# A change to a kernel

A Trainium2 kernel in raw Bass. Each change is traced through the code before it is run; then its result is given, and at the end why.

## The inputs

From the reference program:

~~~python
kernel_name = 'mk_gps_d1_gnn_r8_bf3e38'
~~~

The reference program's inputs, by name, type and shape:

~~~text
x: float32 [1250, 768]
src: int32 [21250]
dst: int32 [21250]
L0_gnn_norm_g: float32 [768]
L0_gnn_norm_b: float32 [768]
L0_gnn_W1: float32 [768, 768]
L0_gnn_a_src1: float32 [4, 192]
L0_gnn_a_dst1: float32 [4, 192]
L0_gnn_b1: float32 [768]
L0_gnn_W2: float32 [768, 192]
L0_gnn_a_src2: float32 [2, 96]
L0_gnn_a_dst2: float32 [2, 96]
L0_gnn_b2: float32 [192]
L0_gnn_Wu: float32 [960, 768]
L0_gnn_bu: float32 [768]
L0_mix_qkv_w: float32 [768, 2304]
L0_mix_qkv_b: float32 [2304]
L0_mix_proj_w: float32 [768, 768]
L0_mix_proj_b: float32 [768]
L0_mix_fc1_w: float32 [768, 3072]
L0_mix_fc1_b: float32 [3072]
L0_mix_fc2_w: float32 [3072, 768]
L0_mix_fc2_b: float32 [768]
L0_mix_ln1_w: float32 [768]
L0_mix_ln1_b: float32 [768]
L0_mix_ln2_w: float32 [768]
L0_mix_ln2_b: float32 [768]
L0_ffn_router_w: float32 [4, 768]
L0_ffn_router_b: float32 [4]
L0_ffn_w1: float32 [4, 768, 1536]
L0_ffn_b1: float32 [4, 1536]
L0_ffn_w2: float32 [4, 1536, 768]
L0_ffn_b2: float32 [4, 768]
L0_ffn_ln_g: float32 [768]
L0_ffn_ln_b: float32 [768]
~~~

## The kernel

This version passes the check below. Parts that the changes do not touch are left out, as marked.

~~~python
from contextlib import ExitStack
import concourse.bass as bass
from concourse import mybir
N = 1250
D = 768
TP = 125
NT = N // TP
NP = NT // 2
CH = 418
NCH = 3
NF = CH * NCH
P = 128
KT = D // P
E = 21250
EPAIR = 2 * TP
NEP = E // EPAIR
H1, C1 = 4, 192
H2, C2 = 2, 96
# ... lines 19 to 34 left out
ds = bass.ds
class Chain:
    def __init__(self, eng, sem):
        self.eng, self.sem, self.n, self.links = eng, sem, 0, 0
# ... lines 39 to 50 left out
    VC[_name] = _c
    _c += _k
NV = _c
NV1 = sum(k for _, k in VROWS)
# ... lines 55 to 61 stand in the diff
WSTAGES = [("W1", KT), ("W2", 2), ("WuT", KT), ("WuB", KT), ("KV", 2 * KT), ("Q", KT), ("PROJ", KT),
           ("MLP", MLP_GROUPS * 2 * KT), ("EXP", TOPK * EXP_GROUPS * 2 * KT)]
WBASE = {}
_n = 0
for _name, _k in WSTAGES:
    WBASE[_name] = _n // 2
    _n += _k
WTOTAL = _n
def gps_layer(nc, A, out):
    ctx = ExitStack()
    with ctx:
        sems = {}
        shared = {}
        def share(kind, tags, counts):
            for name, per_tag in counts.items():
                before = 0
# ... lines 78 to 84 stand in the diff
                                          for k in ("up", "dn", "lo") for s in range(2)})
        share("ln", ("lna", "lnb", "lnl", "lnx", "lnf"), {"st": (NT,) * 5, "ag": (NT,) * 5, "ve": (1, 2, 1, 1, 1),
                                                          "sd": (1,) * 5, "rs": (1, 2, 1, 1, 1)})
        share("gat", ("g1", "g2"), {"S": (2, 2), "S_tr": (2, 2), "srow": (2, 2), "r_out": (32, 32), "ssb": (16 * H1, 0),
# ... lines 89 to 95 left out
        def follow(kind, *parts):
            before = 0
            for name, k in parts:
                shared[name] = (kind, before)
                before += k
# ... lines 101 to 114 stand in the diff
            name = shared.get(name, (name, 0))[0]
            if name not in sems:
                sems[name] = ctx.enter_context(nc.semaphore(name))
            return sems[name]
        def at(name, value):
            name, before = shared.get(name, (name, 0))
            return sem(name), value + (before + 1 if name in LOOPED else before)
        def sb(name, shape, dt, stack=ctx):
            return stack.enter_context(nc.sbuf_tensor(name, shape, dt))
        def dram(name, shape, dt):
            return nc.dram_tensor(name, shape, dt, kind="Internal").ap()
        xn_d = dram("xn_d", (NT, TP, D), fp32)
# ... lines 127 to 132 left out
        madd_d = dram("madd_d", (NT, TP, N), bf16)
# ... lines 134 to 136 left out
        ident = sb("ident", [P, P], fp32)
# ... lines 138 to 146 left out
        rs = sb("rs", [TP, 2, NT], fp32)
        nm = sb("nm", [TP, 2, NT], fp32)
# ... lines 149 to 151 left out
        MU = sb("MU", [TP, NT, 4], fp32)
        Dc = sb("Dc", [TP, NT, 8], fp32)
        mus = sb("mus", [TP, 2, 4], fp32)
# ... lines 155 to 164 left out
        w_hi = [sb(f"w_hi{s}", [P, KT, P], f32r) for s in range(2)]
        w_lo = [sb(f"w_lo{s}", [P, KT, P], f32r) for s in range(2)]
        t0 = [sb(f"t0_{s}", [P, NF], fp32) for s in range(2)]
        Y = sb("Y", [P, KT, NF], fp32)
# ... lines 169 to 187 left out
        XA = area([("X_hi", [P, KT, NF], f32r), ("X_lo", [P, KT, NF], f32r)],
# ... lines 189 to 198 left out
        XC = area([("H_hi", [P, KT, NF], f32r), ("H_lo", [P, KT, NF], f32r)],
                  [("TOK", [TP, NT, D], fp32)] + [(f"xh{s}", [TP, D], fp32) for s in range(2)]
                  + [(f"ft{s}", [P, KT, TP], fp32) for s in range(2)]
                  + [(f"ad{s}", [TP, 2, D], fp32) for s in range(2)],
                  [("Db0", [TP, 2, N], fp32), ("Db1", [TP, 2, N], fp32), ("U0", [P, NF], fp32),
                   ("U1", [P, NF], fp32), ("R", [P, NF], fp32), ("Ph0", [TP, NF], f32r), ("Ph1", [TP, NF], f32r),
# ... lines 205 to 211 stand in the diff
                  [("e2_0", [TP, N], fp32), ("e2_1", [TP, N], fp32), ("pp0", [TP, N], fp32), ("pp1", [TP, N], fp32)],
                  [("ssb", [TP, 4, N], fp32)],
                  [("O2h", [C2, H2, NF], f32r), ("O2l", [C2, H2, NF], f32r)],
                  [("k_tok", [TP, NT, P], fp32), ("v_tok", [TP, NT, P + 2], fp32), ("kT", [P, NF], fp32), ("vT", [P, NF], fp32)],
                  [("m1", [P, NF], fp32), ("m2", [P, NF], fp32), ("m3", [P, NF], fp32)])
        acc = [ctx.enter_context(nc.psum_tensor(f"acc{s}", [P, NCH, 512], fp32)) for s in range(2)]
        aux = ctx.enter_context(nc.psum_tensor("aux", [P, 2, 512], fp32))
        X_hi, X_lo, H_hi, H_lo = XA["X_hi"], XA["X_lo"], XC["H_hi"], XC["H_lo"]
        TOK = XC["TOK"]
        def accf(s, parts=P):
            return acc[s][0:parts, :, 0:CH]
        def f3(ap):
            return ap.rearrange("p (c n) -> p c n", c=NCH)
        def vcol(name, k, parts=P):
            if isinstance(k, int):
                return V[0:parts, VC[name] + k:VC[name] + k + 1]
            return V[0:parts, ds(k + VC[name], 1)]
        block = ctx.enter_context(nc.Block())
        @block.sync
        def _(sp):
            r = 0
            for name, k in VROWS:
                sp.dma_start(t0[0][r:r + k, 0:P], A[name].rearrange("(r p) -> r p", p=P)).then_inc(sem("v_in"), 16)
# ... lines 235 to 239 left out
            sp.dma_start(t0[0][0:2, 2 * P:2 * P + C2], A["gnn_b2"].rearrange("(r p) -> r p", p=C2)).then_inc(sem("v_in"), 16)
            for v, name in enumerate(("src", "dst")):
                sp.dma_start(XA["ei"][:, v, :], A[name].rearrange("(r e) -> r e", e=EPAIR)).then_inc(sem("e_in"), 16)
            for i in range(NT):
                sp.dma_start(TOK[:, i, :], x_t[i]).then_inc(sem("x_in"), 16)
            sp.dma_start(rb[:], A["ffn_router_b"].rearrange("(a n) -> a n", a=1)).then_inc(sem("rb_in"), 16)
            sp.wait_ge(*at("ln0_xn", NT))
            sp.dma_start(xn_d.rearrange("i t d -> t i d"), TOK[:]).then_inc(sem("xn_out"), 16)
            with sp.Fori(0, NP) as i:
                for s in range(2):
                    sp.wait_ge(*at(f"c_madd{s}", i + 1))
                    sp.dma_start(madd_d[ds(2 * i + s, 1)].rearrange("a t n -> (a t) n"),
                                 XA[f"madds{s}"][:, 0:N]).then_inc(sem(f"madd_out{s}"), 16)
# ... lines 253 to 256 left out
            def wload(stage, k, s, src):
                if not (isinstance(k, int) and k == 0):
                    sp.wait_ge(*at(f"w_split{s}", k))
                kp, kt, n = src.shape
# ... lines 261 to 274 stand in the diff
                else:
# ... lines 276 to 286 stand in the diff
                                 rows[:, h, :].partition_broadcast(TP)).then_inc(sem(f"g{g}_ssb"), 16)
# ... lines 288 to 300 stand in the diff
                    for s in range(2):
                        sp.wait_ge(*at(f"ct_out{s}", 16 * NP))
                def db_load(h, ps):
                    for v in range(2):
                        sp.dma_start(XC[f"Db{ps}"][:, v, :].rearrange("t (i u) -> t i u", u=TP),
                                     rows[:, 4 * v + h, :].partition_broadcast(TP)).then_inc(sem(f"g{g}_db{ps}"), 16)
# ... lines 307 to 313 left out
                def he_load(h):
                    if g == 1:
# ... lines 316 to 318 left out
                        sp.dma_start(XA[f"he_raw{h % 2}"][:, :, o:o + C], hv[:, :, h * C:(h + 1) * C]).then_inc(sem(f"g1_he{h % 2}"), 16)
                    else:
                        sp.dma_start(XA["he_raw0"][:, :, h * P:h * P + C], hv[:, :, h * C:(h + 1) * C]).then_inc(sem("g2_he0"), 16)
# ... lines 322 to 332 left out
            for s in range(2):
                wload("W2", WBASE["W2"], s, wcols(A["gnn_W2"], s * C2, C2))
            attention_loads(2, H2, C2, h2_d, A["gnn_a_dst2"], A["gnn_a_src2"])
            def reload(tag, src, after):
                for s_, v_ in after:
# ... lines 338 to 347 stand in the diff
            with sp.Fori(0, KT) as i:
                for s in range(2):
                    wload("KV", WBASE["KV"] + i, s, wcols(A["mix_qkv_w"], (i + (1 + s) * KT) * P))
            gemm_weights("Q", A["mix_qkv_w"][:, 0:D])
            gemm_weights("PROJ", A["mix_proj_w"])
            def addend_loads(tag, srcs, after):
                for s_, v_ in after:
                    sp.wait_ge(*at(s_, v_))
# ... lines 356 to 360 left out
            def xstore(tag, dst):
                for s in range(2):
                    sp.wait_ge(*at(f"{tag}_add{s}", NP))
                sp.dma_start(dst.rearrange("i t d -> t i d"), TOK[:]).then_inc(sem(f"{tag}_tok_out"), 16)
# ... lines 365 to 367 left out
            sp.dma_start(Y[:], gnn_d).then_inc(sem("gnn_back"), 16)
# ... lines 369 to 406 left out
        def _(pe):
# ... lines 408 to 415 left out
            def gemm(s, k, rhs_hi, rhs_lo, a, kt=KT, kp=P, mp=P, ready=None):
                pe.wait_ge(*at(f"w_split{s}", k + 1))
                for kk in range(kt):
                    if ready is not None:
                        pe.wait_ge(*ready(kk))
                    for n, (w, r) in enumerate(((w_hi, rhs_hi), (w_hi, rhs_lo), (w_lo, rhs_hi))):
                        for c in range(NCH):
                            last = nc.tensor.matmul(acc[a][0:mp, c, 0:CH], w[s][0:kp, kk, 0:mp],
                                                    r[0:kp, kk, c * CH:(c + 1) * CH],
                                                    start=(kk == 0 and n == 0), stop=(kk == kt - 1 and n == 2))
                last.then_inc(sem(f"w_done{s}"), 1)
# ... lines 427 to 453 left out
            with pe.Fori(0, NP) as i:
                for s in range(2):
                    t = 2 * i + s
                    pairs = pe.value_load(bnd[0:1, ds(t + NT, 1)], min_val=1, max_val=NEP)
# ... lines 458 to 473 left out
                for s in range(2):
                    pe.wait_ge(*at(f"c_sb{s}", i + 1))
                    for q, (a, b) in enumerate(((0, 4), (4, 8), (8, 10))):
                        bank = (3 * s + q) % 2
                        pe.wait_ge(*at("c_tc", 6 * i + 3 * s + q - (1 if 3 * s + q else 0)))
                        for j in range(a, b):
                            last = nc.tensor.transpose(aux[0:TP, bank, (j - a) * P:(j - a) * P + TP],
                                                       t0[s][0:TP, j * TP:(j + 1) * TP], ident[0:TP, 0:TP])
                        last.then_inc(sem("c_tr"), 1)
            def to_features(tag, frees):
                for f in frees:
# ... lines 485 to 495 stand in the diff
                    pe.wait_ge(*f)
                with pe.Fori(0, NP) as i:
                    for s in range(2):
# ... lines 499 to 547 left out
            for h in range(H1):
                hi, lo = XA[f"he_hi{h % 2}"], XA[f"he_lo{h % 2}"]
# ... lines 550 to 552 left out
            pe.wait_ge(*at("g1_x", KT))
            pe.wait_ge(*at("g1_u", H1))
            pe.wait_ge(*at("g1_o", 3 * H1))
            for s in range(2):
                gemm(s, WBASE["W2"], X_hi, X_lo, s, mp=C2)
            for s in range(2):
                pe.wait_ge(*at(f"w2_y{s}", 1))
# ... lines 560 to 579 stand in the diff
                    pe.wait_ge(*at(f"wut_y{s}", 3))
                    pe.wait_ge(*at(f"wub_y{s}", i))
                    gemm(s, WBASE["WuB"] + i, XD["O2h"], XD["O2l"], s, kt=H2, kp=C2)
            to_features("m", [at("wub_y0", 3), at("wub_y1", 3)])
# ... lines 584 to 687 left out
        def _(pool):
# ... lines 689 to 726 left out
            with pool.Fori(0, NP) as i:
                for s in range(2):
                    pool.wait_ge(*at(f"c_sb{s}", i + 1))
                    pool.wait_ge(*at(f"madd_out{s}", 16 * i))
                    pool.sem_inc(sem("pool_go"), 1)
                    nc.gpsimd.tensor_scalar(XA[f"madds{s}"][:, 0:N], t0[s][0:TP, 0:N], 0.0, -BIG,
                                            ALU.is_equal, ALU.mult).then_inc(sem(f"c_madd{s}"), 1)
            def wsplit(s, k, kp=P, kt=KT, n=P):
                raw, hi, lo = (w[s][0:kp, 0:kt, 0:n] for w in (w_raw, w_hi, w_lo))
                pool.wait_ge(*at(f"w_in{s}", 16 * (k + 1)))
                pool.wait_ge(*at(f"w_done{s}", k))
                pool.sem_inc(sem("pool_go"), 1)
                nc.gpsimd.tensor_copy(hi, raw).then_inc(sem(f"w_hi{s}"), 1)
                pool.wait_ge(*at(f"w_hi{s}", k + 1))
                nc.gpsimd.tensor_tensor(lo, raw, hi.bitcast(fp32), ALU.subtract).then_inc(sem(f"w_split{s}"), 1)
            def wsplits(stage, pairs=3, extra=0, **kw):
# ... lines 743 to 763 stand in the diff
                    s = t % 2
                    if keep:
                        pool.wait_ge(*at(f"{tag}_ev{s}", t // 2 + 1))
                        nc.gpsimd.tensor_copy(Y[:, :, t * TP:(t + 1) * TP], XC[f"ft{s}"][:]).then_inc(sem(f"{tag}_y{s}"), 1)
                    if t + 2 < NT:
                        xh(t + 2)
            to_features("g", 0, [("lnb_rs", 2), ("c_acc0", NP), ("c_acc1", NP), ("c_tc", 3 * NT), ("c_madd0", NP), ("c_madd1", NP),
                                 ("madd_out0", 16 * NP), ("madd_out1", 16 * NP), ("ct_out0", 16 * NP), ("ct_out1", 16 * NP)], pads=True)
            wsplits("W1")
# ... lines 773 to 778 stand in the diff
                nc.gpsimd.memset(XC["R"][:], 0.0).then_inc(sem(f"g{g}_R0"), 1)
                if g == 1:
                    nc.gpsimd.memset(XA["he_raw0"][:, :, C:2 * P], 1.0)
# ... lines 782 to 786 left out
                def split(h):
                    ps = h % 2 if g == 1 else 0
                    pool.wait_ge(*at(f"g{g}_hh", h + 1))
                    nc.gpsimd.tensor_tensor(XA[f"he_lo{ps}"][:], XA[f"he_raw{ps}"][:], XA[f"he_hi{ps}"][:].bitcast(fp32),
                                            ALU.subtract).then_inc(sem(f"g{g}_hs"), 1)
# ... lines 792 to 803 left out
            def stage_y(tag, frees):
                for s_, v_ in frees:
                    pool.wait_ge(*at(s_, v_))
                with pool.Fori(0, NP) as i:
                    for s in range(2):
                        pool.wait_ge(*at(f"{tag}_yt{s}", i))
                        nc.gpsimd.tensor_copy(XC[f"ft{s}"][:], Y[:, :, ds((2 * i + s) * TP, TP)]).then_inc(sem(f"{tag}_ys{s}"), 1)
# ... lines 811 to 821 stand in the diff
            wsplits("KV", KT)
            pool.wait_ge(*at("kv_h", 7 * KT))
            with pool.Fori(0, 3) as i:
                for s in range(2):
# ... lines 826 to 830 left out
                    nc.gpsimd.tensor_tensor(XD["kvf"][:, 1, :], KVf[:, ds(m, 1), P:P + 1].rearrange("p a n -> p (a n)").broadcast_to([P, P]),
                                            bdiag[:], ALU.mult).then_inc(sem("q_mf"), 1)
                    pool.wait_ge(*at("q_mf", m + 1))
                    pool.sem_inc(sem("pool_go"), 1)
                    nc.gpsimd.tensor_copy(XD[f"m_h{s}"][:], XD["kvf"][:]).then_inc(sem("q_mh"), 1)
                    pool.wait_ge(*at("q_mh", m + 1))
                    nc.gpsimd.tensor_tensor(XD[f"m_l{s}"][:], XD["kvf"][:], XD[f"m_h{s}"][:].bitcast(fp32), ALU.subtract).then_inc(sem("q_mat"), 1)
# ... lines 838 to 849 left out
        def _(act):
            A_ = nc.scalar.activation
# ... lines 852 to 859 left out
            A_(V[0:C2, VC["gnn_b2"]:VC["gnn_b2"] + 2], aux[0:C2, 0, 2 * P:2 * P + 2], ACT.Copy).then_inc(sem("v_cp"), 1)
            ln_root("lna", 1)
            act.wait_ge(*at("lna_rs", 1))
            with act.Fori(0, NT) as i:
                A_(TOK[:, ds(i, 1), :], TOK[:, ds(i, 1), :], ACT.Identity, scale=rs[:, 0, ds(i, 1)],
                   bias=nm[:, 0, ds(i, 1)]).then_inc(sem("ln0_xn"), 1)
            ln_root("lnb", 2)
            with act.Fori(0, NP) as i:
                for s in range(2):
                    act.wait_ge(*at(f"c_acc{s}", i + 1))
                    act.wait_ge(*at(f"c_madd{s}", i))
                    A_(f3(t0[s][0:TP, :]), accf(s, TP), ACT.Copy).then_inc(sem(f"c_sb{s}"), 1)
                for s in range(2):
                    for q, (a, b) in enumerate(((0, 4), (4, 8), (8, 10))):
# ... lines 874 to 876 left out
                        A_(XA[f"ctb{s}"][:, a:b, :],
                           aux[0:TP, (3 * s + q) % 2, 0:(b - a) * P].rearrange("p (j n) -> p j n", n=P)[:, :, 0:TP],
                           ACT.Copy).then_inc(sem("c_tc"), 1)
            def to_features(tag, g, b, frees=(), keep=False):
                for s_, v_ in frees:
                    act.wait_ge(*at(s_, v_))
                with act.Fori(0, NP) as i:
                    for s in range(2):
                        act.wait_ge(*at(f"{tag}_tr{s}", i + 1))
                        act.wait_ge(*at(f"{tag}_lo{s}", i))
# ... lines 887 to 893 stand in the diff
            with act.Fori(0, 3) as i:
                for s in range(2):
# ... lines 896 to 907 stand in the diff
                    act.wait_ge(*at(f"g{g}_he{ps}", 16 * (h // 2 + 1) if g == 1 else 32))
                    A_(XA[f"he_hi{ps}"][:], XA[f"he_raw{ps}"][:], ACT.Copy).then_inc(sem(f"g{g}_hh"), 1)
                def weights(h, i):
                    n = i + NP * h
                    for s in range(2):
                        act.wait_ge(*at(f"g{g}_a{s}", n + 1))
                        act.wait_ge(*at(f"g{g}_p{s}", n))
                        A_(t0[s][0:TP, 0:N], XD[f"e2_{s}"][:], ACT.Exp,
                           bias=S2[:, ds(2 * i + s, 1), h:h + 1].rearrange("p a b -> p (a b)")).then_inc(sem(f"g{g}_e{s}"), 1)
                    for s in range(2):
                        act.wait_ge(*at(f"g{g}_p{s}", n + 1))
                        act.wait_ge(*at(f"g{g}_pu{s}", n))
                        A_(XC[f"Ph{s}"][:, 0:N], XD[f"pp{s}"][:], ACT.Copy).then_inc(sem(f"g{g}_ph{s}"), 1)
                def sums(h):
# ... lines 922 to 925 left out
                    if g == 1:
                        A_(f3(XC["U0"][:]), accf(0), ACT.Copy)
                        A_(f3(XC["U1"][:]), accf(1), ACT.Copy).then_inc(sem("g1_u"), 1)
                    else:
                        A_(f3(XC[f"U{h}"][:]), accf(h), ACT.Copy).then_inc(sem("g2_u"), 1)
                high(0)
                for h in range(H):
# ... lines 933 to 935 left out
                        sums(h - 1)
                    if h + 1 < H and g == 1:
                        high(h + 1)
# ... lines 939 to 944 stand in the diff
                A_(X_hi[:, m, :], Y[:, m, :], ACT.Identity, bias=vcol("gnn_b1", m)).then_inc(sem("g1_xh"), 1)
# ... lines 946 to 965 stand in the diff
                act.wait_ge(*at(done, m))
                A_(f3(t0[0][:]), accf(0), ACT.Exp, bias=vcol("mix_qkv_b", bias))
                A_(f3(t0[1][:]), accf(0), ACT.Relu, bias=vcol("mix_qkv_b", bias)).then_inc(sem(ready), 1)
# ... lines 969 to 976 left out
            def up(tag, wb, groups, func, bias):
                with act.Fori(0, groups) as g:
                    with act.Fori(0, 3) as i:
                        for s in range(2):
                            act.wait_ge(*at(f"w_done{s}", wb + 6 * g + i + 1))
# ... lines 982 to 992 left out
            for e in range(TOPK):
                er = act.value_load(rti[0:1, e:e + 1], min_val=0, max_val=EXP - 1)
                args = (f"e{e}", WBASE["EXP"] + 6 * EXP_GROUPS * e, EXP_GROUPS)
                bias = lambda m: vcol("ffn_b1", er * (2 * KT) + m)
# ... lines 997 to 1005 left out
            with act.Fori(0, NP) as i:
                for s in range(2):
                    act.wait_ge(*at(f"f_out{s}", 16 * i))
                    A_(XC[f"xh{s}"][:], TOK[:, ds(2 * i + s, 1), :].rearrange("p a n -> p (a n)"), ACT.Identity,
                       scale=rs[:, 0, ds(2 * i + s, 1)], bias=nm[:, 0, ds(2 * i + s, 1)]).then_inc(sem(f"f_n{s}"), 1)
        @block.vector
        def _(dve):
# ... lines 1013 to 1071 left out
            with dve.Fori(0, NT) as t:
                p0 = dve.value_load(bnd[0:1, ds(t, 1)], min_val=0, max_val=NEP - 1)
                pairs = dve.value_load(bnd[0:1, ds(t + NT, 1)], min_val=1, max_val=NEP)
# ... lines 1075 to 1082 left out
            def split_tiles(tag, frees=(), pool_sum=False):
                for s_, v_ in frees:
                    dve.wait_ge(*at(s_, v_))
                with dve.Fori(0, NP) as i:
# ... lines 1087 to 1093 stand in the diff
                        dve.wait_ge(*at(f"{tag}_hi{s}", i + 1))
                        v.tensor_tensor(X_lo[:, :, ds(t * TP, TP)], ft[:], X_hi[:, :, ds(t * TP, TP)].bitcast(fp32),
# ... lines 1096 to 1102 stand in the diff
                        v.tensor_copy(HT[:, a:b, ds(col, width)],
                                      aux[0:TP, (bank0 + q) % 2, 0:(b - a) * P].rearrange("p (t n) -> p t n", n=P)[:, :, 0:width]
                                      ).then_inc(sem(f"g{g}_h"), 1)
                with dve.Fori(0, blocks // 2) as i:
# ... lines 1107 to 1109 left out
                dve.wait_ge(*at(f"g{g}_ab", 32))
                with dve.Fori(0, NT) as i:
                    dve.wait_ge(*at(f"g{g}_s", i))
# ... lines 1113 to 1138 stand in the diff
                dve.wait_ge(*at(f"g{g}_S", 1))
                v.tensor_tensor(Sd[:], S[:], S2[:], ALU.subtract)
                ch.link(v.tensor_tensor(Dc[:, :, 0:H], MU[:, :, 0:H], dst, ALU.add))
# ... lines 1142 to 1144 left out
                v.tensor_tensor(Dc[:, :, 4:4 + H], dst2, MU[:, :, 0:H], ALU.subtract).then_inc(sem(f"g{g}_S"), 1)
            def head_weights(g, H):
# ... lines 1147 to 1149 left out
                def weights(h, a, b):
                    with dve.Fori(a, b) as i:
                        n = i + NP * h
                        for s in range(2):
                            dve.wait_ge(*at(f"g{g}_e{s}", n))
                            v.scalar_tensor_tensor(out=XD[f"e2_{s}"][:], in0=XC[f"Db{h % 2}"][:, 0, :],
                                                   scalar=Sd[:, ds(2 * i + s, 1), h:h + 1].rearrange("p a b -> p (a b)"),
                                                   in1=XC[f"Db{h % 2}"][:, 1, :], op0=ALU.add, op1=ALU.max).then_inc(sem(f"g{g}_a{s}"), 1)
                        for s in range(2):
# ... lines 1159 to 1161 left out
                            v.scalar_tensor_tensor(out=XD[f"pp{s}"][:], in0=t0[s][0:TP, 0:N], scalar=1.0, in1=XC[f"CT{s}"][:],
                                                   op0=ALU.min, op1=ALU.mult).then_inc(sem(f"g{g}_p{s}"), 1)
                def norm(h):
                    dve.wait_ge(*at(f"g{g}_u", h + 1))
                    if g == 1:
                        rows, U = (slice(64, 128), "U1") if h % 2 == 0 else (slice(0, 64), "U0")
# ... lines 1168 to 1170 left out
                    else:
                        rows, U = slice(96, 128), f"U{h}"
                        parts = [(slice(0, 96), f"U{h}", h)]
                    if h:
                        dve.wait_ge(*at(f"g{g}_nb", 3 * h))
                    v.reciprocal(R[rows, 0:N], XC[U][rows, 0:N]).then_inc(sem(f"g{g}_R"), 1)
                    for c in range(NCH):
# ... lines 1178 to 1184 stand in the diff
                    weights(h, 0, 2)
                    if h:
                        norm(h - 1)
# ... lines 1188 to 1205 stand in the diff
                for s in range(2):
                    dve.wait_ge(*at(f"w_done{s}", WBASE["WuB"] + i + 1))
# ... lines 1208 to 1214 stand in the diff
                    dve.wait_ge(*at("kv_tr", tr))
                v.scalar_tensor_tensor(out=XD["kT"][:], in0=t0[0][:], scalar=1.0, in1=t0[1][:],
                                       op0=ALU.min, op1=ALU.add).then_inc(sem("kv_kT"), 1)
            def vT_part(m, tr):
                dve.wait_ge(*at("w_done1", WBASE["KV"] + 1 + m))
                if tr is not None:
                    dve.wait_ge(*at("kv_tr", tr))
                v.tensor_scalar(f3(XD["vT"][:]), accf(1), vcol("mix_qkv_b", m + 2 * KT), None, ALU.add).then_inc(sem("kv_vT"), 1)
            def tok_part(name, first):
                for q, (a, b) in enumerate(GROUPS):
                    dve.wait_ge(*at("kv_tr", first + q + 1))
                    v.tensor_copy(XD[name][:, a:b, 0:P],
                                  aux[0:TP, q % 2, 0:(b - a) * P].rearrange("p (t n) -> p t n", n=P)).then_inc(sem("kv_h"), 1)
# ... lines 1228 to 1231 left out
            dve.wait_ge(*at("kv_ones", 1))
# ... lines 1233 to 1356 left out
            with dve.Fori(0, NP) as i:
                for s in range(2):
                    xh = XC[f"xh{s}"][:]
# ... lines 1360 to 1383 left out
~~~

## The check

Each version is built for the chip and then run in the instruction-level simulator with its race detector on. The run must end, and the outputs must be finite and agree with the reference within bounds. A version can fail by a data race, a semaphore race, a deadlock, NaN or inf, wrong values, a read of memory that it has not written, or a refusal by the build. The simulator fills memory that was never written with NaN and refuses most reads of bytes that still belong to an earlier tile.

## Change 1, to the kernel above

~~~diff
--- before.py
+++ after.py
@@ -55,7 +55,7 @@
 NV2 = sum(k for _, k in VROWS2)
 BY_SLOT = """act_tile block_out c_acc c_madd ct_out dve_half f_o gat_ct gat_e gat_lo gat_mad gat_mu gat_mx gat_p
 gat_ph gat_pu mlp_dn mlp_lo mlp_up oh oh_used q_num t2_aa tf_ev tf_lo tf_tr tf_xh tile_out tt_ad tt_add
-tt_ys tt_yt w_done w_hi w_in w_split x_y""".split()
+tt_ys tt_yt u_in w_done w_hi w_in w_split x_y""".split()
 SINGLE = """c_tc c_tr e0_mish e1_mish f_x2 gat_R gat_h gat_hs gat_o gat_s gat_tr gat_u kv_h kv_kT kv_ka kv_tr kv_vT
 ln0_xn q_a q_ah q_att q_den q_hi q_lo q_mat q_mf q_mh q_mul q_rec q_s""".split()
 LOOPED = SINGLE + [name + slot for name in BY_SLOT for slot in "01"]
@@ -78,7 +78,8 @@
                 for tag, k in zip(tags, per_tag):
                     shared[f"{tag}_{name}"] = (f"{kind}_{name}", before)
                     before += k
-        share("tf", "gumlx", {f"{k}{s}": (NP,) * 5 for k in ("xh", "tr", "ev", "lo") for s in range(2)})
+        share("tf", "gumlx", {f"{k}{s}": (NP,) * 5 for k in ("tr", "ev", "lo") for s in range(2)}
+              | {f"xh{s}": (NP, 0, NP, NP, NP) for s in range(2)})
         share("tt", ("t1", "t2", "t3"), {f"{k}{s}": (NP,) * 3 for k in ("ys", "yt", "add") for s in range(2)}
               | {f"ad{s}": (16 * NP, 32 * NP, 0) for s in range(2)})
         share("mlp", ("ml", "e0", "e1"), {f"{k}{s}": (3 * MLP_GROUPS, 3 * EXP_GROUPS, 3 * EXP_GROUPS)
@@ -101,14 +102,14 @@
         follow("pe_once", ("v_tr", 1), ("e_tr", 1), ("e_bb", 1), ("e_row", 1), ("r_log", 1), ("r_gb", 1))
         follow("dve_once", ("e_f", 2), ("e_cmm", 2), ("e_ec", 1), ("e_bc", 1), ("bnd", 1), ("r_pool", 1), ("r_idx", 1),
                ("r_d", 1), ("r_gates", 1))
-        follow("pool_once", ("g_pad", 1), ("u_pad", 1), ("kv_ones", 1))
-        follow("load", ("x_in", 16 * NT), ("u_tok", 16 * NT), ("m_tok", 16 * NT), ("gnn_back", 16), ("gb_in", 48))
+        follow("pool_once", ("g_pad", 1), ("u_pad", 1), ("m_pad", 1), ("kv_ones", 1))
+        follow("load", ("x_in", 16 * NT), ("m_tok", 16 * NT), ("gnn_back", 16), ("gb_in", 48))
         follow("store", ("xn_out", 16), ("gnn_out", 16), ("t1_tok_out", 16), ("t2_tok_out", 16))
         for s in range(2):
             follow(f"block_out{s}", (f"w1_y{s}", 3), (f"w2_y{s}", 1), (f"wut_y{s}", 3), (f"wub_y{s}", 3), (f"pj_y{s}", 3))
             follow(f"act_tile{s}", (f"c_sb{s}", NP), (f"f_n{s}", NP))
             follow(f"tile_out{s}", (f"madd_out{s}", 16 * NP), (f"f_out{s}", 16 * NP))
-            follow(f"dve_half{s}", (f"g_hi{s}", NP), (f"g1_a{s}", NP * H1), (f"g2_a{s}", NP * H2), (f"u_hi{s}", NP),
+            follow(f"dve_half{s}", (f"g_hi{s}", NP), (f"g1_a{s}", NP * H1), (f"u_hi{s}", NP), (f"g2_a{s}", NP * H2),
                    (f"m_hi{s}", NP), (f"l_hi{s}", NP), (f"ml_hi{s}", 3 * MLP_GROUPS), (f"x_hi{s}", NP),
                    (f"e0_hi{s}", 3 * EXP_GROUPS), (f"e1_hi{s}", 3 * EXP_GROUPS), (f"f_m{s}", NP))
         def sem(name):
@@ -205,7 +206,10 @@
                    ("Pl0", [TP, NF], f32r), ("Pl1", [TP, NF], f32r), ("CT0", [TP, N], u16), ("CT1", [TP, N], u16)],
                   [("HT", [TP, NT, D], fp32), ("ab", [TP, 2, D], fp32),
                    ("pr", [TP, 8, C1], fp32), ("srow", [80, TP], fp32),
-                   ("mad0", [TP, N], bf16), ("mad1", [TP, N], bf16), ("trash", [TP, 4, N], bf16)])
+                   ("mad0", [TP, N], bf16), ("mad1", [TP, N], bf16), ("trash", [TP, 4, N], bf16)],
+                  [("HT2", [TP, NT, H2 * C2], fp32), ("ab2", [TP, 2, H2 * C2], fp32), ("pr2", [TP, 2 * H2, C2], fp32),
+                   ("srow2", [80, TP], fp32), ("trash2", [TP, H2, N], bf16), ("mads2", [TP, NT, N], bf16)]
+                  + [(f"uxh{s}", [TP, D], fp32) for s in range(2)] + [(f"uft{s}", [P, KT, TP], fp32) for s in range(2)])
         XD = area([("q_hi", [P, NF], f32r), ("q_lo", [P, NF], f32r), ("rden", [P, NF], fp32)]
                   + [(f"m_{b}{s}", [P, 2, P], f32r) for b in ("h", "l") for s in range(2)]
                   + [("kvf", [P, 2, P], fp32)],
@@ -261,14 +265,14 @@
                 sp.dma_start(w_raw[s][0:kp, 0:kt, 0:n], src).then_inc(sem(f"w_in{s}"), 16)
             def wcols(W, c, n=P, kp=P):
                 return W.rearrange("(k p) n -> p k n", p=kp)[:, :, ds(c, n)]
-            def gemm_weights(stage, W, n=P, kp=P, pairs=3):
-                with sp.Fori(0, pairs) as i:
+            def gemm_weights(stage, W, n=P, kp=P, pairs=(0, 3)):
+                with sp.Fori(*pairs) as i:
                     for s in range(2):
                         wload(stage, WBASE[stage] + i, s, wcols(W, (2 * i + s) * n, n, kp))
             gemm_weights("W1", A["gnn_W1"])
             def attention_loads(g, H, C, h_d, adst, asrc):
                 W = H * C
-                ab = XC["ab"]
+                HT, ab, srow = ((XC[k + ("2" if g == 2 else "")]) for k in ("HT", "ab", "srow"))
                 if g == 1:
                     for s in range(2):
                         sp.wait_ge(*at(f"g_lo{s}", NP))
@@ -276,11 +280,17 @@
                     sp.wait_ge(*at("g1_o", 3 * H1))
                 for v, a in enumerate((asrc, adst)):
                     sp.dma_start(ab[:, v, 0:W], a.rearrange("h c -> (h c)").partition_broadcast(TP)).then_inc(sem(f"g{g}_ab"), 16)
+                if g == 2:
+                    sp.dma_start(XC["mads2"][:], madd_d.rearrange("j t n -> t j n")).then_inc(sem("g2_mad0"), 16)
+                    sp.wait_ge(*at("xn_out", 16))
+                    for s in range(2):
+                        sp.dma_start(XC[f"uxh{s}"][:], xn_d[s]).then_inc(sem(f"u_in{s}"), 16)
+                    gemm_weights("WuT", A["gnn_Wu"][0:D, :], pairs=(0, 1))
                 sp.wait_ge(*at(f"g{g}_h", (3 * KT if g == 1 else 3 * H2)))
-                sp.dma_start(h_d.rearrange("i t d -> t i d"), XC["HT"][:, :, 0:W]).then_inc(sem(f"g{g}_h_out"), 16)
+                sp.dma_start(h_d.rearrange("i t d -> t i d"), HT[:, :, 0:W]).then_inc(sem(f"g{g}_h_out"), 16)
                 rows = row_d[2 * (g - 1)]
                 sp.wait_ge(*at(f"g{g}_srow", 1))
-                sp.dma_start(rows.rearrange("i c t -> (i c) t"), XC["srow"][:]).then_inc(sem(f"g{g}_r_out"), 16)
+                sp.dma_start(rows.rearrange("i c t -> (i c) t"), srow[:]).then_inc(sem(f"g{g}_r_out"), 16)
                 sp.wait_ge(*at(f"g{g}_r_out", 16))
                 for h in range(H):
                     sp.dma_start(XD["ssb"][:, h, :].rearrange("t (i u) -> t i u", u=TP),
@@ -288,13 +298,19 @@
                 if g == 1:
                     for s in range(2):
                         sp.wait_ge(*at(f"madd_out{s}", 16 * NP))
-                with sp.Fori(0, NP) as i:
-                    for s in range(2):
-                        sp.wait_ge(*at(f"g{g}_mx{s}", i))
-                        sp.dma_start(XC[f"mad{s}"][:], madd_d[ds(2 * i + s, 1)].rearrange("a t n -> (a t) n")).then_inc(sem(f"g{g}_mad{s}"), 16)
+                    with sp.Fori(0, NP) as i:
+                        for s in range(2):
+                            sp.wait_ge(*at(f"g{g}_mx{s}", i))
+                            sp.dma_start(XC[f"mad{s}"][:], madd_d[ds(2 * i + s, 1)].rearrange("a t n -> (a t) n")).then_inc(sem(f"g{g}_mad{s}"), 16)
+                else:
+                    with sp.Fori(1, NP) as i:
+                        for s in range(2):
+                            sp.wait_ge(*at(f"u_tr{s}", i))
+                            sp.dma_start(XC[f"uxh{s}"][:], xn_d[ds(2 * i + s, 1)].rearrange("a t d -> (a t) d")).then_inc(sem(f"u_in{s}"), 16)
+                    gemm_weights("WuT", A["gnn_Wu"][0:D, :], pairs=(1, 3))
                 rows = row_d[2 * (g - 1) + 1]
                 sp.wait_ge(*at(f"g{g}_srow", 2))
-                sp.dma_start(rows.rearrange("i c t -> (i c) t"), XC["srow"][:]).then_inc(sem(f"g{g}_r_out"), 16)
+                sp.dma_start(rows.rearrange("i c t -> (i c) t"), srow[:]).then_inc(sem(f"g{g}_r_out"), 16)
                 sp.wait_ge(*at(f"g{g}_r_out", 32))
                 sp.wait_ge(*at(f"g{g}_h_out", 16))
                 if g == 1:
@@ -338,10 +354,8 @@
                     sp.wait_ge(*at(s_, v_))
                 for i in range(NT):
                     sp.dma_start(TOK[:, i, :], src[i]).then_inc(sem(f"{tag}_tok"), 16)
-            reload("u", xn_d, [("g2_o", 3 * H2), ("xn_out", 16)])
-            gemm_weights("WuT", A["gnn_Wu"][0:D, :])
             gemm_weights("WuB", A["gnn_Wu"][D:D + H2 * C2, :], kp=C2)
-            reload("m", xn_d, [("u_lo0", NP), ("u_lo1", NP)])
+            reload("m", xn_d, [("g2_x", H2)])
             sp.wait_ge(*at("wub_y1", 3))
             sp.wait_ge(*at("wub_y0", 3))
             sp.dma_start(gnn_d, Y[:]).then_inc(sem("gnn_out"), 16)
@@ -485,11 +499,15 @@
                     pe.wait_ge(*f)
                 with pe.Fori(0, NP) as i:
                     for s in range(2):
-                        pe.wait_ge(*at(f"{tag}_xh{s}", i + 1))
+                        if tag == "u":
+                            pe.wait_ge(*at(f"u_in{s}", 16 * (i + 1)))
+                        else:
+                            pe.wait_ge(*at(f"{tag}_xh{s}", i + 1))
                         pe.wait_ge(*at(f"{tag}_ev{s}", i))
                         for m in range(KT):
                             last = nc.tensor.transpose(acc[s][:, m // 4, (m % 4) * P:(m % 4) * P + TP],
-                                                       XC[f"xh{s}"][:, m * P:(m + 1) * P], ident[0:TP, 0:TP])
+                                                       XC[("uxh" if tag == "u" else "xh") + str(s)][:, m * P:(m + 1) * P],
+                                                       ident[0:TP, 0:TP])
                         last.then_inc(sem(f"{tag}_tr{s}"), 1)
             def to_tokens(tag, frees):
                 for f in frees:
@@ -560,20 +578,24 @@
                 transpose_tiles(t0[s], C2, s, "g2", 3 * s, s, s)
             pe.wait_ge(*at("g2_h", 3 * H2))
             attention_rows(2, 1)
+            to_features("u", [])
+            for s in range(2):
+                pe.wait_ge(*at(f"u_ev{s}", NP))
+                pe.wait_ge(*at(f"u_lo{s}", NP))
+            def wut(a, b):
+                with pe.Fori(a, b) as i:
+                    for s in range(2):
+                        pe.wait_ge(*at(f"wut_y{s}", i))
+                        gemm(s, WBASE["WuT"] + i, X_hi, X_lo, s)
+            wut(0, 2)
             attention_rows(2, 2)
+            wut(2, 3)
             for h in range(H2):
+                pe.wait_ge(*at(f"wut_y{h}", 3))
                 hi, lo = XA["he_hi0"], XA["he_lo0"]
                 attention_head(2, h, [(h, hi[:, :, h * P:(h + 1) * P], lo[:, :, h * P:(h + 1) * P])],
                                (lambda: attention_norm(2, h - 1, 2)) if h else None)
             attention_norm(2, H2 - 1, 2)
-            to_features("u", [at("g2_u", H2)])
-            for s in range(2):
-                pe.wait_ge(*at(f"u_ev{s}", NP))
-                pe.wait_ge(*at(f"u_lo{s}", NP))
-            with pe.Fori(0, 3) as i:
-                for s in range(2):
-                    pe.wait_ge(*at(f"wut_y{s}", i))
-                    gemm(s, WBASE["WuT"] + i, X_hi, X_lo, s)
             pe.wait_ge(*at("g2_x", H2))
             with pe.Fori(0, 3) as i:
                 for s in range(2):
@@ -743,21 +765,20 @@
                 with pool.Fori(0, pairs) as i:
                     for s in range(2):
                         wsplit(s, WBASE[stage] + extra + i, **kw)
+            def x_pads(tag):
+                nc.gpsimd.memset(X_hi[:, :, N:NF].bitcast(fp32), 0.0)
+                nc.gpsimd.memset(X_lo[:, :, N:NF].bitcast(fp32), 0.0).then_inc(sem(f"{tag}_pad"), 1)
             def to_features(tag, k, frees, pads=False, keep=False):
                 for s_, v_ in frees:
                     pool.wait_ge(*at(s_, v_))
                 if pads:
-                    nc.gpsimd.memset(X_hi[:, :, N:NF].bitcast(fp32), 0.0)
-                    nc.gpsimd.memset(X_lo[:, :, N:NF].bitcast(fp32), 0.0).then_inc(sem(f"{tag}_pad"), 1)
+                    x_pads(tag)
                 def xh(t):
                     s = t % 2
                     if t >= 2:
                         pool.wait_ge(*at(f"{tag}_tr{s}", t // 2))
-                    if k is None:
-                        nc.gpsimd.tensor_copy(XC[f"xh{s}"][:], TOK[:, t, :]).then_inc(sem(f"{tag}_xh{s}"), 1)
-                    else:
-                        nc.gpsimd.tensor_scalar(XC[f"xh{s}"][:], TOK[:, t, :], rs[:, k, t:t + 1], nm[:, k, t:t + 1],
-                                                ALU.mult, ALU.add).then_inc(sem(f"{tag}_xh{s}"), 1)
+                    nc.gpsimd.tensor_scalar(XC[f"xh{s}"][:], TOK[:, t, :], rs[:, k, t:t + 1], nm[:, k, t:t + 1],
+                                            ALU.mult, ALU.add).then_inc(sem(f"{tag}_xh{s}"), 1)
                 xh(0)
                 xh(1)
                 for t in range(NT):
@@ -773,6 +794,9 @@
             def attention(g, H, C):
                 pool.wait_ge(*at(f"g{g}_r_out", 32))
                 pool.wait_ge(*at(f"g{g}_h_out", 16))
+                if g == 2:
+                    for s in range(2):
+                        pool.wait_ge(*at(f"w_done{s}", WBASE["WuT"] + 3))
                 for s in range(2):
                     for k in ("Ph", "Pl"):
                         nc.gpsimd.memset(XC[f"{k}{s}"][:, N:NF].bitcast(fp32), 0.0)
@@ -811,11 +835,13 @@
             attention(1, H1, C1)
             for s in range(2):
                 wsplit(s, WBASE["W2"], n=C2)
+            for s in range(2):
+                pool.wait_ge(*at(f"w_done{s}", WBASE["W2"] + 1))
+            x_pads("u")
+            wsplits("WuT")
             attention(2, H2, C2)
-            to_features("u", None, [("u_tok", 16 * NT), ("g2_hs", 1)], pads=True)
-            wsplits("WuT")
             wsplits("WuB", kp=C2, kt=H2)
-            to_features("m", 1, [("m_tok", 16 * NT)])
+            to_features("m", 1, [("m_tok", 16 * NT)], pads=True)
             pool.wait_ge(*at("wub_y0", 3))
             pool.wait_ge(*at("wub_y1", 3))
             nc.gpsimd.memset(XD["v_tok"][:, :, P:P + 2], 1.0).then_inc(sem("kv_ones"), 1)
@@ -887,7 +913,7 @@
                         if keep:
                             act.wait_ge(*at(f"{tag}_y{s}", i))
                         for m in range(KT):
-                            last = A_(XC[f"ft{s}"][:, m, :], acc[s][:, m // 4, (m % 4) * P:(m % 4) * P + TP],
+                            last = A_(XC[("uft" if tag == "u" else "ft") + str(s)][:, m, :], acc[s][:, m // 4, (m % 4) * P:(m % 4) * P + TP],
                                       ACT.Identity, scale=vcol(g, m), bias=vcol(b, m))
                         last.then_inc(sem(f"{tag}_ev{s}"), 1)
             to_features("g", "gnn_norm_g", "gnn_norm_b")
@@ -896,12 +922,20 @@
                     act.wait_ge(*at(f"w_done{s}", WBASE["W1"] + i + 1))
                     act.wait_ge(*at("g1_h", 6 * i))
                     A_(f3(t0[s][:]), accf(s), ACT.Copy).then_inc(sem(f"w1_y{s}"), 1)
+            def attention_row(g, n):
+                act.wait_ge(*at(f"g{g}_S_tr", n))
+                if n == 2:
+                    act.wait_ge(*at(f"g{g}_r_out", 16))
+                A_(XC["srow" if g == 1 else "srow2"][:], aux[0:80, 0, 0:TP], ACT.Copy).then_inc(sem(f"g{g}_srow"), 1)
+            def blocks_out(stage, ysem, bias, frees=(), pairs=(0, 3)):
+                for s_, v_ in frees:
+                    act.wait_ge(*at(s_, v_))
+                with act.Fori(*pairs) as i:
+                    for s in range(2):
+                        act.wait_ge(*at(f"w_done{s}", WBASE[stage] + i + 1))
+                        A_(Y[:, ds(2 * i + s, 1), :].rearrange("p a (c n) -> p (a c) n", c=NCH), accf(s), ACT.Identity,
+                           bias=vcol(bias, 2 * i + s)).then_inc(sem(f"{ysem}{s}"), 1)
             def attention(g, H):
-                for n in range(2):
-                    act.wait_ge(*at(f"g{g}_S_tr", n + 1))
-                    if n:
-                        act.wait_ge(*at(f"g{g}_r_out", 16))
-                    A_(XC["srow"][:], aux[0:80, 0, 0:TP], ACT.Copy).then_inc(sem(f"g{g}_srow"), 1)
                 def high(h):
                     ps = h % 2 if g == 1 else 0
                     act.wait_ge(*at(f"g{g}_ones", 1))
@@ -939,6 +973,8 @@
                     with act.Fori(1, NP) as i:
                         weights(h, i)
                 sums(H - 1)
+            attention_row(1, 1)
+            attention_row(1, 2)
             attention(1, H1)
             act.wait_ge(*at("g1_o", 3 * H1))
             for m in range(KT):
@@ -946,20 +982,15 @@
             for s in range(2):
                 act.wait_ge(*at(f"w_done{s}", WBASE["W2"] + 1))
                 A_(f3(t0[s][0:C2, :]), accf(s, C2), ACT.Copy).then_inc(sem(f"w2_y{s}"), 1)
+            attention_row(2, 1)
+            to_features("u", "one", "zero")
+            blocks_out("WuT", "wut_y", "gnn_bu", [("g1_x", KT)], (0, 2))
+            attention_row(2, 2)
+            blocks_out("WuT", "wut_y", "gnn_bu", (), (2, 3))
             attention(2, H2)
             act.wait_ge(*at("g2_o", 3 * H2))
             for h in range(H2):
-                A_(XD["O2h"][:, h, :], Y[0:C2, h, :], ACT.Identity, bias=vcol("gnn_b2", h, C2)).then_inc(sem("g2_xh"), 1)
-            def blocks_out(stage, ysem, bias, frees=()):
-                for s_, v_ in frees:
-                    act.wait_ge(*at(s_, v_))
-                with act.Fori(0, 3) as i:
-                    for s in range(2):
-                        act.wait_ge(*at(f"w_done{s}", WBASE[stage] + i + 1))
-                        A_(Y[:, ds(2 * i + s, 1), :].rearrange("p a (c n) -> p (a c) n", c=NCH), accf(s), ACT.Identity,
-                           bias=vcol(bias, 2 * i + s)).then_inc(sem(f"{ysem}{s}"), 1)
-            to_features("u", "one", "zero")
-            blocks_out("WuT", "wut_y", "gnn_bu", [("g2_x", H2)])
+                A_(XD["O2h"][:, h, :], XC[f"U{h}"][0:C2, :], ACT.Identity, bias=vcol("gnn_b2", h, C2)).then_inc(sem("g2_xh"), 1)
             to_features("m", "mix_ln1_w", "mix_ln1_b")
             def elu_parts(m, s, done, k, ready, bias):
                 act.wait_ge(*at(f"w_done{s}", k))
@@ -1087,7 +1118,7 @@
                     for s in range(2):
                         t = 2 * i + s
                         dve.wait_ge(*at(f"{tag}_ev{s}", i + 1))
-                        ft = XC[f"ft{s}"]
+                        ft = XC[("uft" if tag == "u" else "ft") + str(s)]
                         v.tensor_copy(X_hi[:, :, ds(t * TP, TP)], ft[:]).then_inc(sem(f"{tag}_hi{s}"), 1)
                         if pool_sum:
                             v.tensor_reduce(pool_i[:, ds(t, 1), :].rearrange("p a k -> p (a k)"), ft[:], AX.X, ALU.add)
@@ -1096,7 +1127,7 @@
                                         ALU.subtract).then_inc(sem(f"{tag}_lo{s}"), 1)
             split_tiles("g", [("g_pad", 1)])
             def head_terms(g, H, C, width, blocks):
-                HT, ab = XC["HT"], XC["ab"]
+                HT, ab, pr = (XC[k + ("2" if g == 2 else "")] for k in ("HT", "ab", "pr"))
                 def group(m, col, first, bank0):
                     for q, (a, b) in enumerate(GROUPS):
                         dve.wait_ge(*at(f"g{g}_tr", first + q + 1))
@@ -1113,26 +1144,35 @@
                     for k in range(2):
                         for h in range(H):
                             last = v.scalar_tensor_tensor(
-                                out=XC["pr"][:, 4 * k + h, 0:C], in0=HT[:, ds(i, 1), h * C:(h + 1) * C].rearrange("p a n -> p (a n)"),
+                                out=pr[:, H * k + h, 0:C], in0=HT[:, ds(i, 1), h * C:(h + 1) * C].rearrange("p a n -> p (a n)"),
                                 scalar=1.0, in1=ab[:, k, h * C:(h + 1) * C], op0=ALU.mult, op1=ALU.mult,
                                 accum_out=S[:, ds(i, 1), 4 * k + h:4 * k + h + 1].rearrange("p a n -> p (a n)"))
                     last.then_inc(sem(f"g{g}_s"), 1)
                 dve.wait_ge(*at(f"g{g}_s", NT))
                 v.tensor_scalar(S2[:], S[:], NEG, None, ALU.mult).then_inc(sem(f"g{g}_S"), 1)
+            def maxima(g, H):
+                if g == 2:
+                    dve.wait_ge(*at("g2_mad0", 16))
                 dve.wait_ge(*at(f"g{g}_ssb", 16 * H))
-                with dve.Fori(0, NP) as i:
-                    for s in range(2):
-                        dve.wait_ge(*at(f"g{g}_mad{s}", 16 * (i + 1)))
-                        dve.wait_ge(*at(f"g{g}_mu{s}", i))
-                        dve.sem_inc(sem("dve_go"), 1)
-                        for h in range(H):
-                            last = v.tensor_tensor_reduce(out=XC["trash"][:, h, :], in0=XD["ssb"][:, h, :], in1=XC[f"mad{s}"][:],
-                                                          scale=1.0, scalar=-3e38, op0=ALU.add, op1=ALU.max,
-                                                          accum_out=mus[:, s, h:h + 1])
-                        last.then_inc(sem(f"g{g}_mx{s}"), 1)
-                        dve.wait_ge(*at(f"g{g}_mx{s}", i + 1))
-                        v.tensor_copy(MU[:, ds(2 * i + s, 1), 0:H].rearrange("p a h -> p (a h)"),
-                                      mus[:, s, 0:H]).then_inc(sem(f"g{g}_mu{s}"), 1)
+                def tile_maxima(i, s, mask, trash):
+                    dve.wait_ge(*at(f"g{g}_mu{s}", i))
+                    dve.sem_inc(sem("dve_go"), 1)
+                    for h in range(H):
+                        last = v.tensor_tensor_reduce(out=trash[:, h, :], in0=XD["ssb"][:, h, :], in1=mask,
+                                                      scale=1.0, scalar=-3e38, op0=ALU.add, op1=ALU.max,
+                                                      accum_out=mus[:, s, h:h + 1])
+                    last.then_inc(sem(f"g{g}_mx{s}"), 1)
+                    dve.wait_ge(*at(f"g{g}_mx{s}", i + 1))
+                    v.tensor_copy(MU[:, ds(2 * i + s, 1), 0:H].rearrange("p a h -> p (a h)"),
+                                  mus[:, s, 0:H]).then_inc(sem(f"g{g}_mu{s}"), 1)
+                if g == 1:
+                    with dve.Fori(0, NP) as i:
+                        for s in range(2):
+                            dve.wait_ge(*at(f"g{g}_mad{s}", 16 * (i + 1)))
+                            tile_maxima(i, s, XC[f"mad{s}"][:], XC["trash"])
+                else:
+                    for t in range(NT):
+                        tile_maxima(t // 2, t % 2, XC["mads2"][:, t, :], XC["trash2"])
                 for s in range(2):
                     dve.wait_ge(*at(f"g{g}_mu{s}", NP))
                 dst, dst2 = S[:, :, 4:4 + H], S2[:, :, 4:4 + H]
@@ -1178,7 +1218,8 @@
                         cs = slice(c * CH, (c + 1) * CH)
                         dve.wait_ge(*at(f"g{g}_nb", 3 * h + c + 1))
                         for r, u, blk in parts:
-                            last = v.tensor_tensor(Y[r, blk, cs], XC[u][r, cs], aux[r, c % 2, 0:CH], ALU.mult)
+                            out_ = Y[r, blk, cs] if g == 1 else XC[u][r, cs]
+                            last = v.tensor_tensor(out_, XC[u][r, cs], aux[r, c % 2, 0:CH], ALU.mult)
                         last.then_inc(sem(f"g{g}_o"), 1)
                 for h in range(H):
                     dve.wait_ge(*at(f"g{g}_db{h % 2}", 32 * (h // 2 + 1)))
@@ -1188,18 +1229,20 @@
                     weights(h, 2, NP)
                 norm(H - 1)
             head_terms(1, H1, C1, P, KT)
+            maxima(1, H1)
             head_weights(1, H1)
             for m in range(KT):
                 dve.wait_ge(*at("g1_xh", m + 1))
                 v.scalar_tensor_tensor(out=X_lo[:, m, :], in0=Y[:, m, :], scalar=vcol("gnn_b1", m), in1=X_hi[:, m, :].bitcast(fp32),
                                        op0=ALU.add, op1=ALU.subtract).then_inc(sem("g1_x"), 1)
             head_terms(2, H2, C2, C2, 2)
+            split_tiles("u", [("u_pad", 1)])
+            maxima(2, H2)
             head_weights(2, H2)
             for h in range(H2):
                 dve.wait_ge(*at("g2_xh", h + 1))
-                v.scalar_tensor_tensor(out=XD["O2l"][:, h, :], in0=Y[0:C2, h, :], scalar=vcol("gnn_b2", h, C2),
+                v.scalar_tensor_tensor(out=XD["O2l"][:, h, :], in0=XC[f"U{h}"][0:C2, :], scalar=vcol("gnn_b2", h, C2),
                                        in1=XD["O2h"][:, h, :].bitcast(fp32), op0=ALU.add, op1=ALU.subtract).then_inc(sem("g2_x"), 1)
-            split_tiles("u", [("u_pad", 1)])
             def yblock(m):
                 return Y[:, ds(m, 1), :].rearrange("p a (c n) -> p (a c) n", c=NCH)
             with dve.Fori(0, 3) as i:
@@ -1208,7 +1251,7 @@
                     dve.wait_ge(*at(f"wut_y{s}", 3))
                     v.scalar_tensor_tensor(out=yblock(2 * i + s), in0=accf(s), scalar=vcol("mix_fc2_b", 2 * i + s), in1=yblock(2 * i + s),
                                            op0=ALU.add, op1=ALU.add).then_inc(sem(f"wub_y{s}"), 1)
-            split_tiles("m")
+            split_tiles("m", [("m_pad", 1)])
             def kT_part(m, tr):
                 dve.wait_ge(*at("kv_ka", m + 1))
                 if tr is not None:
~~~

### Trace

1. Hunks in order.
- Constants: `u_in` joins BY_SLOT. `tf_xh` gives tag u zero counts.
- `follow`: `m_pad` is added, `u_tok` leaves, and `u_hi` moves ahead of `g2_a`.
- XC gains a layout: HT2, ab2, pr2, srow2, trash2, mads2, uxh0/1, uft0/1.
- SP: mads2, uxh and WuT loads move inside `attention_loads(2)`. `reload("u")` goes. `reload("m")` waits `g2_x`.
- PE: u transposes and `wut(0,2)` precede `attention_rows(2,2)`, and `wut(2,3)` follows it. Heads wait `wut_y{h}`.
- Pool: `x_pads("u")` and `wsplits("WuT")` precede `attention(2)`, which waits `w_done` at WuT+3.
- ACT: rows, features and `blocks_out` interleave. O2h reads U.
- DVE: `maxima` is split from `head_terms`, `split_tiles("u")` sits between them, and the norm writes U in place.

2. XC size. The new layout is 7680+1536+1536+500+5000+25000+6144+6000 = 53396 bytes per partition. H_hi plus H_lo take 60192, so the area does not grow.

3. Does the new layout hit live g1 data? If layouts start together, mads2 is at 16252..41252 (Db1, U0, U1, R, Ph0, Ph1) and uxh/uft run to 53396 (Ph1, Pl0, Pl1). The SP queue passes `sp.wait_ge(*at("g1_o", 3 * H1))` first. The twelfth `g1_o` follows the last norm, hence the last head matmuls and their U copies. That line closes it for the DMAs, and ACT's `act.wait_ge(*at("g1_o", 3 * H1))` closes it for srow2 and uft.

4. Does g2 overwrite the new layout early? Db loads start after `g2_r_out` 32. That needs `g2_srow` 2, hence the final `S`, hence `g2_mu{s}` at NP, so mads2 and HT2 have been read and trash2 has been written. The Pool pad memsets in Ph0, Ph1 and Pl0 land in mads2, uxh and uft; Pool waits for all three WuT pairs, which follow `u_lo` NP.

5. `u_in`: slot s is first loaded directly, then for i=1..4 after `u_tr{s}` reaches i. PE waits 16, 32, ..., 80. Only one DMA per slot is in flight, so no partial count can satisfy a wait. `g2_mad0` receives one 16 above g1's base, and DVE waits exactly that.

6. Shared orders. DVE increments run g1_a, u_hi, g2_a, matching `follow`. `block_out` runs w1 3, w2 1, wut 3, wub 3. `tf_xh` for m starts at NP, right for u's zero. Pool order is g_pad, u_pad, m_pad, kv_ones. These agree.

7. Deadlock? WBASE: W1 0, W2 3, WuT 4, WuB 7. SP loads k=4 after split 4 (W2), then k=5 and 6 after the uxh loop, before waiting `g2_srow` 2. Pool splits k=5 after `w_done` 5. PE gemm k=4 needs `u_lo` 5, which DVE gives before `maxima`. ACT evacuates pairs 0 and 1, then copies row 2. PE issues `attention_rows(2, 2)` after those two pairs. No engine waits on something behind itself in the printed lines.

8. PSUM. The u transposes reuse acc after `w2_y{s}`; gemm i waits `wut_y{s}` at i; head h waits `wut_y{h}` at 3. All closed.

9. Y and U. `blocks_out` writes Y after `g1_x` KT, the last reader of g1's Y. The g2 norm no longer writes Y, so WuT results survive. O2h reads U after `g2_o` 6, and O2l waits `g2_xh`. TOK at bytes 0..30720 covers U0 and U1; `reload("m", xn_d, [("g2_x", H2)])` comes after both reads.

10. X pads. `x_pads("u")` follows `w_done` of W2 on both slots, and DVE waits `u_pad`. The m pads are rewritten after `m_tok`, which needs `g2_x`. Both are ordered. `pr2[:, H*k+h]` peaks at 3 of 4 rows.

11. XA holds X_hi/X_lo in one layout and the head operands `he_raw0`, `he_hi0`, `he_lo0` in another. Formerly `he_raw0` for g2 was loaded when X had only been read by W2, and the u features came after attention. Now X holds u features until the sixth WuT gemm. Which wait holds the `he_raw0` DMA back?
- SP, before its load helpers, waits `g2_srow` 2, `g2_r_out` 32 and `g2_h_out` 16.
- `g2_srow` 2 comes from ACT after `blocks_out(..., (0, 2))`, which proves `w_done{s}` 6 only.
- On PE, `wut(2, 3)` is issued after `attention_rows(2, 2)`, so `g2_srow` 2 says nothing about the third pair.
- SP's last WuT load (k=6) waits `w_split{s}` 6, which proves the split for pair 1 and not the third gemm.
- `if g == 1:` then adds only `ct_out` waits; g=2 gets none.
- `sp.dma_start(XA["he_raw0"][:, :, h * P:h * P + C], ...)` has no printed wait in its own branch.

12. Do Pool's or ACT's new waits cover it? Pool waits `w_done{s}` at WuT+3 before the ones memset. ACT `high` waits `g2_ones` and `g2_he0` separately, so the DMA is not shown to depend on the ones. In g1 the ones are columns 192:256 of he_raw0, beside head 0's data, so disjoint memset and load would need no SP wait on `ones`. Lines 307-313 and 322-332 are left out, and so is XA's exact layout. No added line mentions WuT there; only an old wait, such as one on `ones`, could close it.

13. Consequence: the DMA may write X bytes while PE streams them for `gemm(s, WBASE["WuT"] + 2, ...)`. Nothing printed orders the accesses, and a race detector looks at order.

14. Weighing. Space, semaphore counts, PSUM, Y/U and the queue cycle close. The one open place is the g2 `he_raw0` load against the third WuT pair reading X_hi/X_lo. The forecast is a data race there, with real doubt because an omitted older wait may close it.

Verdict before the run: it fails with a data race (chance of passing: 47 in 100).

### Result

The version passed the check.

## Why change 1 passed

A near version read memory that it had not written, or went out of bounds:

~~~text
RuntimeError: Attempt to read data for sbuf tensor X_hi (id: 42) accessed memory that's potentially conflicting with
  - he_raw0 (line 124, 
~~~

From that version to this one:

~~~diff
--- before.py
+++ after.py
@@ -103,5 +103,5 @@
         follow("dve_once", ("e_f", 2), ("e_cmm", 2), ("e_ec", 1), ("e_bc", 1), ("bnd", 1), ("r_pool", 1), ("r_idx", 1),
                ("r_d", 1), ("r_gates", 1))
-        follow("pool_once", ("g_pad", 1), ("u_pad", 1), ("kv_ones", 1))
+        follow("pool_once", ("g_pad", 1), ("u_pad", 1), ("m_pad", 1), ("kv_ones", 1))
         follow("load", ("x_in", 16 * NT), ("m_tok", 16 * NT), ("gnn_back", 16), ("gb_in", 48))
         follow("store", ("xn_out", 16), ("gnn_out", 16), ("t1_tok_out", 16), ("t2_tok_out", 16))
@@ -842,5 +842,5 @@
             attention(2, H2, C2)
             wsplits("WuB", kp=C2, kt=H2)
-            to_features("m", 1, [("m_tok", 16 * NT)])
+            to_features("m", 1, [("m_tok", 16 * NT)], pads=True)
             pool.wait_ge(*at("wub_y0", 3))
             pool.wait_ge(*at("wub_y1", 3))
@@ -1252,5 +1252,5 @@
                     v.scalar_tensor_tensor(out=yblock(2 * i + s), in0=accf(s), scalar=vcol("mix_fc2_b", 2 * i + s), in1=yblock(2 * i + s),
                                            op0=ALU.add, op1=ALU.add).then_inc(sem(f"wub_y{s}"), 1)
-            split_tiles("m")
+            split_tiles("m", [("m_pad", 1)])
             def kT_part(m, tr):
                 dve.wait_ge(*at("kv_ka", m + 1))
~~~

The X pads are where it could most easily have broken. `split_tiles` writes `X_hi` and `X_lo` only in tile columns, 0 to 1249, while each gemm on them reads `CH * NCH` = 1254. For these features, columns 1250 to 1253 come only from `x_pads`. Before the change, the u features with `pads=True` ran after `attention(2, H2, C2)`, so their zeros served m as well. Now `x_pads("u")` runs before that attention, whose `he_raw0` load lands on bytes of `X_hi`.

The near version kept `to_features("m", 1, [("m_tok", 16 * NT)])` without pads. Its message has a read of `X_hi` conflicting with `he_raw0`. The cut message does not name the reader; likely it is a PE gemm after the m features. All three differing hunks close this. `pads=True` rewrites the zeros. `split_tiles("m", [("m_pad", 1)])` makes DVE wait for them, and the m gemms follow DVE's splits. The `follow` entry places `m_pad` before `kv_ones`, in Pool's order.

The rewrite comes late enough: `m_tok` follows `reload("m", xn_d, [("g2_x", H2)])`, and `g2_x` follows the last head. The deciding rule, that the simulator refuses most reads of bytes that still belong to an earlier tile, is stated in the check and seen in the message.

On a chip. No chip run of this version is shown, and a pass in the simulator leaves that open.

The trace in hindsight. Steps 11 to 14 turned an open question into the forecast: `sp.dma_start(XA["he_raw0"][:, :, h * P:h * P + C], ...)` against the third WuT pair. Step 12 itself allowed that an older wait could close it, yet step 14 made the missing printed wait a data race. The pass with the race detector on shows that the simulator found the accesses ordered; the ordering line is not among those printed, likely a wait tied to the ones memset that Pool issues after `w_done{s}` at WuT+3.

Step 10 reached the real place but closed it on order alone: "The m pads are rewritten after `m_tok`". It did not ask why m now needs pads. Step 11 already had the overlay of `he_raw0` on X. Joined with `ds(t * TP, TP)` in `split_tiles` and the gemm's `c * CH:(c + 1) * CH`, it shows that columns 1250 to 1253 lose their zeros during attention 2. The byte sums of steps 2 and 3 hold on recount.

To carry over. When a stage is moved ahead of one that overlays the same buffer, list every byte that a later stage inherited from it, padding columns included, and check that someone rewrites them and that the reader waits for it.
